# A change to a kernel

A Trainium2 kernel in Tile for eight cores. Each change is traced through the code before it is run; then its result is given, and at the end why.

## The inputs

From the reference program:

~~~python
kernel_name = 'mk_xattn_ffn_d1_seqx_r4_397407'
~~~

The reference program's inputs, by name, type and shape, before any split over the cores:

~~~text
x: bfloat16 [4, 512, 256]
ctx_1024: bfloat16 [4, 512, 256]
mask_BxS2_ff1: bfloat16 [4, 512]
L0_xattn_wq: bfloat16 [256, 256]
L0_xattn_wk: bfloat16 [256, 256]
L0_xattn_wv: bfloat16 [256, 256]
L0_xattn_ln_gamma: bfloat16 [256]
L0_xattn_ln_beta: bfloat16 [256]
L0_xattn_dense_w: bfloat16 [256, 256]
L0_xattn_dense_b: bfloat16 [256]
L0_ffn_gate_w: bfloat16 [8, 256]
L0_ffn_w1: bfloat16 [8, 1024, 256]
L0_ffn_w2: bfloat16 [8, 256, 1024]
~~~

## The kernel

This version passes the check below. Lines that stand in the diff are not repeated here, as marked.

~~~python
import numpy as np
import ml_dtypes
from concourse import mybir, bass
AF = mybir.ActivationFunctionType
OP = mybir.AluOpType
BF = mybir.dt.bfloat16
F32 = mybir.dt.float32
ALL = [list(range(8))]
AX = mybir.AxisListType
CAP = 96
NU = CAP // 16
def input_shard_spec():
    b = ("core_a", "core_b")
    e = ("core_a", "core_b", "hbm")
    return {
        "ctx_1024": (b, "hbm", None),
        "mask_BxS2_ff1": (b, "hbm"),
        "L0_ffn_w1": (e, None, None),
        "L0_ffn_w2": (e, None, None),
    }
def _consts():
    p = np.arange(128)
    blk = (p[:, None] // 16 == p[None, :] // 16).astype(np.float32)
    tri = (p[:, None] < p[None, :]).astype(np.float32)
    iota8 = np.broadcast_to(np.arange(8)[None, :], (128, 8))
    blkq = ((p[:, None] % 32) // 16 == np.arange(32)[None, :] // 16).astype(np.float32)
    iota_ce = np.broadcast_to(np.repeat(np.arange(1, CAP + 1), 8)[None, :], (128, 8 * CAP))
    a, g, m = p // 32, (p // 4) % 8, p % 4
    perm = np.zeros((128, 128))
    perm[p, (m // 2) * 64 + (m % 2) * 32 + g * 4 + a] = 1
    return np.concatenate([blkq, iota8, blk, tri, perm, iota_ce], axis=1).astype(ml_dtypes.bfloat16)
NC1 = 32 + 8 + 3 * 128
def kernel(tc, ins, outs):
    nc = tc.nc
    V, S, G, T, SP = nc.vector, nc.scalar, nc.gpsimd, nc.tensor, nc.sync
    x, ctx, msk = ins["x"], ins["ctx_1024"], ins["mask_BxS2_ff1"]
    wq, wk, wv = ins["L0_xattn_wq"], ins["L0_xattn_wk"], ins["L0_xattn_wv"]
    gam, bet = ins["L0_xattn_ln_gamma"], ins["L0_xattn_ln_beta"]
    dw, db = ins["L0_xattn_dense_w"], ins["L0_xattn_dense_b"]
    gw, w1, w2 = ins["L0_ffn_gate_w"], ins["L0_ffn_w1"], ins["L0_ffn_w2"]
    out = outs[0]
    cd = nc.inline_tensor(_consts(), name="ktable")
    S.preload_act_table_set("natural_log_exp_and_others")
    def rsqrt(out_ap, in_ap, eps, scale=1.0):
        S.activation(out=out_ap, in_=in_ap, func=AF.Ln, scale=scale, bias=eps)
        S.activation(out=out_ap, in_=out_ap, func=AF.Exp, scale=-0.5)
    with (
        tc.sbuf_pool(name="sb", bufs=1) as sb,
        tc.tile_pool(name="wk2", bufs=2) as wp,
        tc.psum_pool(name="ps", bufs=1) as ps,
        tc.manual_schedule(),
    ):
        def tp():
            return ps.tile([128, 1024], BF, name="tp", tag="tp", bufs=2)
        def mm():
            return ps.tile([128, 512], F32, name="mm", tag="mm", bufs=4)
        def sm():
            return ps.tile([128, 512], F32, name="sm", tag="sm", bufs=1)
        cst = sb.tile([128, NC1 + 8 * CAP], BF, name="cst")
        ones = sb.tile([128, 128], BF, name="ones")
        ident_t = sb.tile([128, 128], BF, name="ident")
        pa = sb.tile([128, 128], BF, name="pa")
        pb = sb.tile([128, 128], BF, name="pb")
        warm = sb.tile([128, 512], BF, name="warm")
        ctx_s = sb.tile([128, 2, 256], BF, name="ctx_s")
        x_s = sb.tile([128, 2, 256], BF, name="x_s")
        x_r = sb.tile([128, 2, 256], BF, name="x_r")
        wk_s = sb.tile([128, 2, 256], BF, name="wk_s")
        wv_s = sb.tile([128, 2, 256], BF, name="wv_s")
        wq_s = sb.tile([128, 2, 256], BF, name="wq_s")
        dw_s = sb.tile([128, 2, 256], BF, name="dw_s")
        w1_s = sb.tile([128, 8, 256], BF, name="w1_s")
        w2_s = sb.tile([128, 2, 1024], BF, name="w2_s")
        gw_s = sb.tile([8, 256], BF, name="gw_s")
        msk_s = sb.tile([128, 2], BF, name="msk_s")
        gb = sb.tile([128, 2, 256], BF, name="gb")
# ... lines 77 to 86 stand in the diff
        S.dma_start(out=wv_s[:], in_=wv[:, :].rearrange("(k p) n -> p k n", p=128))
        xv = x[:, :, :].rearrange("(s r) t d -> r t s d", r=2)
        for r in range(2):
            SP.dma_start(out=x_s[r * 64:(r + 1) * 64, :, :], in_=xv[r, bass.ds(pid * 64, 64), :, :])
        SP.dma_start(out=wq_s[:], in_=wq[:, :].rearrange("(k p) n -> p k n", p=128))
        SP.dma_start(out=dw_s[:], in_=dw[:, :].rearrange("(k p) n -> p k n", p=128))
        SP.dma_start(out=gw_s[:], in_=gw[:, :])
        SP.dma_start(out=db_s[:], in_=db[:].unsqueeze(0))
        xrv = x[:, :, :].flatten_outer_dims().rearrange("(g c t m) d -> m g c t d", c=8, t=2, m=2)
        for m in range(2):
            SP.dma_start(out=x_r[m * 64:(m + 1) * 64, :, :], in_=xrv[m, :, pid, :, :])
        SP.dma_start(out=w1_s[:], in_=w1[0, :, :].rearrange("(t p) d -> p t d", p=128))
        SP.dma_start(out=w2_s[:], in_=w2[0, :, :].rearrange("(t p) f -> p t f", p=128))
# ... lines 100 to 110 stand in the diff
        blkq = cst[:, 0:32]
        iota8 = cst[:, 32:40]
        blk = cst[:, 40:168]
        tri = cst[:, 168:296]
        perm = cst[:, 296:424]
        iota_ce = cst[:, NC1:NC1 + 8 * CAP]
        keep_warm(5)
        ctxT = sb.tile([128, 2, 256], BF, name="ctxT")
        for k in range(2):
            p = tp()
# ... lines 121 to 191 stand in the diff
                T.matmul(kvp[:, i * 130:(i + 1) * 130], lhsT=kp[:, j, i * 128:(i + 1) * 128], rhs=vv[:, j, i, :], start=(j == 0 and i == 0), stop=(j == 1), skip_group_check=True)
        kvv = kvp[:, 0:260].rearrange("p (i n) -> p i n", i=2)
        kvt = sb.tile([128, 2, 32], F32, name="kvt")
        kvb = sb.tile([128, 2, 34], BF, name="kvb")
        ks2 = sb.tile([128, 2], F32, name="ks2")
        S.copy(out=ks2[:], in_=kvv[:, :, 129])
        S.copy(out=kvb[:, :, 32:34], in_=kvv[:, :, 128:130])
        for q in range(4):
            r = slice(q * 32, (q + 1) * 32)
            V.tensor_tensor(out=kvt[r, :, :], in0=kvv[r, :, q * 32:(q + 1) * 32], in1=gq[r, 0, :, :], op=OP.mult)
        for i in range(2):
            V.scalar_tensor_tensor(out=kvb[:, i, 0:32], in0=gq[:, 1, i, :], scalar=ks2[:, i:i + 1], in1=kvt[:, i, :], op0=OP.mult, op1=OP.add)
        ekv = sb.tile([128, 8, 68], BF, name="ekv")
        with tc.collective(replica_groups=ALL, shared_outs=[ekv[:]], sems=1) as cc:
            cc.remote_dma_broadcast_einops(ekv[:], kvb[:].rearrange("p i n -> p (i n)"), remote_sem=cc.sems[0], repeat="R p f -> S p R f")
            cc.wait_inc(cc.sems[0], 16, acquire=[ekv[:]])
        gps = sm()
        for g in range(2):
            for i in range(2):
                T.matmul(gps[:, g * 2 + i:g * 2 + i + 1], lhsT=gb[0:1, g, i * 128:(i + 1) * 128], rhs=ones[0:1, 0:1], start=True, stop=True)
        gpf = sb.tile([128, 2, 2], F32, name="gpf")
        stq = sb.tile([128, 2, 6], F32, name="stq")
        mvq = sb.tile([128, 2, 2], F32, name="mvq")
# ... lines 215 to 340 stand in the diff
        rs3 = sb.tile([128, 2], F32, name="rs3")
        st3 = sb.tile([128, 2, 6], F32, name="st3")
        mv3 = sb.tile([128, 2, 2], F32, name="mv3")
# ... lines 344 to 351 stand in the diff
        ixf = sb.tile([128, 2, 2], F32, name="ixf")
# ... lines 353 to 370 stand in the diff
        T.matmul(pp[:, 8:16], lhsT=tri, rhs=mask[:, 1, :], start=False, stop=True)
        V.scalar_tensor_tensor(out=pm[:].rearrange("p t e -> p (t e)"), in0=pp[:, 0:16], scalar=1.0, in1=mask[:].rearrange("p t e -> p (t e)"), op0=OP.add, op1=OP.mult)
        sel = sb.tile([128, 2, 8 * CAP], BF, name="sel")
        for c0, c1 in ((0, 64), (64, CAP)):
            for t in range(2):
                V.tensor_tensor(
                    out=sel[:, t, c0 * 8:c1 * 8].rearrange("p (c e) -> p c e", e=8), in0=iota_ce[:, c0 * 8:c1 * 8].rearrange("p (c e) -> p c e", e=8),
                    in1=pm[:, t, :].unsqueeze(1).broadcast_to([128, c1 - c0, 8]), op=OP.is_equal)
        xsA = sb.tile([128, 8, 2, 64], BF, name="xsA")
        xsB = sb.tile([128, 8, 2, 32], BF, name="xsB")
        xrA = sb.tile([128, 8, 2, 64], BF, name="xrA")
        xrB = sb.tile([128, 8, 2, 32], BF, name="xrB")
        with tc.collective(replica_groups=ALL, shared_outs=[xrA[:], xrB[:]], sems=2) as cc:
            for n, (xs, xr, c0, c1) in enumerate(((xsA, xrA, 0, 64), (xsB, xrB, 64, CAP))):
                w = (c1 - c0) * 8
                for k in range(2):
                    p = mm()
                    for t in range(2):
                        T.matmul(p[:, 0:w], lhsT=xn3[:, t, k * 128:(k + 1) * 128], rhs=sel[:, t, c0 * 8:c1 * 8], start=(t == 0), stop=(t == 1))
                    (V.tensor_copy if k else S.copy)(out=xs[:, :, k, :], in_=p[:, 0:w].rearrange("p (c e) -> p e c", e=8))
                cc.remote_dma_broadcast_einops(
# ... lines 392 to 412 stand in the diff
        og = sb.tile([128, 2, 2, 8], BF, name="og")
        gte = sb.tile([128, 2, 8], BF, name="gte")
        V.tensor_tensor(out=dl[:], in0=mx[:, :, 1], in1=mx[:, :, 0], op=OP.subtract)
        for t in range(2):
            S.activation(out=ee[:, t:t + 1], in_=dl[:, t:t + 1], func=AF.Exp, scale=rs3[:, t:t + 1])
        V.tensor_scalar(out=g1[:, :, 0], in0=ee[:], scalar1=1.0, scalar2=None, op0=OP.add)
        V.reciprocal(out=g1[:, :, 0], in_=g1[:, :, 0])
        V.tensor_tensor(out=g1[:, :, 1], in0=ee[:], in1=g1[:, :, 0], op=OP.mult)
        V.tensor_tensor(
            out=og[:].rearrange("p t s e -> p (t s) e"), in0=oh[:].rearrange("p t s e -> p (t s) e"),
            in1=g1[:].rearrange("p t s -> p (t s)").unsqueeze(2).broadcast_to([128, 4, 8]), op=OP.mult)
        V.tensor_tensor(out=gte[:], in0=og[:, :, 0, :], in1=og[:, :, 1, :], op=OP.add)
        cT = sb.tile([128, 2, NU, 128], BF, name="cT")
        def combine_matrix():
            for t in range(2):
                sw = wp.tile([128, 8 * CAP], BF, name="sw")
                V.tensor_tensor(
                    out=sw[:].rearrange("p (c e) -> p c e", e=8), in0=sel[:, t, :].rearrange("p (c e) -> p c e", e=8),
                    in1=gte[:, t, :].unsqueeze(1).broadcast_to([128, CAP, 8]), op=OP.mult)
                p = tp()
                for u in range(NU):
                    T.transpose(p[:, u * 128:(u + 1) * 128], sw[:, u * 128:(u + 1) * 128], ident)
                S.copy(out=cT[:, t, :, :].rearrange("p u n -> p (u n)"), in_=p[:, 0:NU * 128])
        ys = sb.tile([128, NU, 256], BF, name="ys")
        yr = sb.tile([128, NU, 256], BF, name="yr")
        every = [sb.tile([128, 8, 256], BF, name=f"every{t}") for t in range(2)]
        fin = sb.tile([128, 2, 256], BF, name="fin")
        with tc.collective(replica_groups=ALL, shared_outs=[yr[:], every[0][:], every[1][:]], sems=6) as cc:
            def ret(n, u0, u1):
                cc.remote_dma_broadcast_einops(
                    yr[:, u0:u1, :].rearrange("p u d -> p (u d)"), ys[:, u0:u1, :].rearrange("p u d -> p (u d)"),
                    remote_sem=cc.sems[n], rearrange="R (S c) f -> S (c R) f", sizes={"c": 16})
                cc.wait_inc(cc.sems[n], 16, acquire=[yr[:, u0:u1, :]])
            n = 0
            for xr, u0, u1 in ((xrA, 0, 4), (xrB, 4, NU)):
                nu = u1 - u0
                hT = sb.tile([128, 8, nu, 128], BF, name=f"hT{u0}")
                if u0:
                    combine_matrix()
                for t in range(8):
                    p = mm()
                    for k in range(2):
                        T.matmul(
                            p[:, 0:nu * 128].rearrange("p (u r c) -> p u r c", r=8, c=16), lhsT=w1T[:, k, t * 128:(t + 1) * 128],
                            rhs=xr[:, :, k, :].rearrange("p r (u c) -> p u r c", c=16), start=(k == 0), stop=(k == 1))
                    dst = hT[:, t, :, :].rearrange("p u c -> p (u c)")
                    if t % 2 == 0:
                        S.activation(out=dst, in_=p[:, 0:nu * 128], func=AF.Relu)
                    else:
                        V.tensor_scalar(out=dst, in0=p[:, 0:nu * 128], scalar1=0.0, scalar2=None, op0=OP.max)
                for v in range(nu // 2):
                    p = mm()
                    for s in range(2):
                        for t in range(8):
                            T.matmul(p[:, s * 256:(s + 1) * 256], lhsT=hT[:, t, 2 * v + s, :], rhs=w2T[:, t, :], start=(t == 0), stop=(t == 7))
                        (V.tensor_copy if s else S.copy)(out=ys[:, u0 + 2 * v + s, :], in_=p[:, s * 256:(s + 1) * 256])
                    ret(n, u0 + 2 * v, u0 + 2 * v + 2)
                    n += 1
            ov = out[:, :, :].flatten_outer_dims().rearrange("(g c t m) d -> t m g c d", c=8, t=2, m=2)
            for t in range(2):
                p = mm()
                for u in range(NU):
                    T.matmul(p[:, 0:256], lhsT=cT[:, t, u, :], rhs=yr[:, u, :], start=(u == 0), stop=(u == NU - 1))
                V.tensor_tensor(out=fin[:, t, :], in0=p[:, 0:256], in1=x2[:, t, :], op=OP.add)
                cc.remote_dma_broadcast_einops(every[t][:], fin[:, t, :], remote_sem=cc.sems[n], repeat="R p f -> S p R f")
                cc.wait_inc(cc.sems[n], 16, acquire=[every[t][:]])
                n += 1
                for m in range(2):
                    (SP, S)[m].dma_start(out=ov[t, m], in_=every[t][m * 64:(m + 1) * 64, :, :])
~~~

## The check

Each version is built for the chip and then run in the instruction-level simulator with its race detector on. The run must end, and the outputs must be finite and agree with the reference within bounds. A version can fail by a data race, a semaphore race, a deadlock, NaN or inf, wrong values, a read of memory that it has not written, or a refusal by the build. The simulator fills memory that was never written with NaN and refuses most reads of bytes that still belong to an earlier tile. Tile gives a tile its slot at its first write; tiles of one tag take their slots in the order in which the code first writes them, while other ready work may be reordered; a deadlock over slots is found when the kernel is built.

## Change 1, to the kernel above

~~~diff
--- before.py
+++ after.py
@@ -77,10 +77,10 @@
         db_s = sb.tile([1, 256], BF, name="db_s")
         KVx = sb.tile([128, 4, 2, 128], BF, name="KVx")
         ident = ident_t[:]
-        wps = ps.tile([128, 512], F32, name="wps")
         def keep_warm(n):
+            p = ps.tile([128, 512], F32, name="wt", tag="wt", bufs=1)
             for _ in range(n):
-                T.matmul(wps[:], lhsT=warm[:, 0:128], rhs=warm[:], start=True, stop=True)
+                T.matmul(p[:], lhsT=warm[:, 0:128], rhs=warm[:], start=True, stop=True)
         pid = SP.partition_id()
         S.dma_start(out=ctx_s[:], in_=ctx[0, :, :].rearrange("(p j) d -> p j d", j=2))
         S.dma_start(out=wk_s[:], in_=wk[:, :].rearrange("(k p) n -> p k n", p=128))
@@ -100,11 +100,11 @@
         V.memset(ones[:], 1.0)
         V.memset(warm[:], 0.0)
         V.memset(pb[:], -1.0 / 256)
-        V.memset(KVx[:], 0.0)
         G.affine_select(out=ident, in_=ones[:], pattern=[[-1, 128]], compare_op=OP.is_equal, fill=0.0, base=0, channel_multiplier=1)
+        G.memset(KVx[:], 0.0)
+        G.dma_start(out=msk_s[:], in_=msk[0, :].rearrange("(p j) -> p j", j=2))
         G.dma_start(out=gb[:, 0, :], in_=gam[:].partition_broadcast(128))
         G.dma_start(out=gb[:, 1, :], in_=bet[:].partition_broadcast(128))
-        G.dma_start(out=msk_s[:], in_=msk[0, :].rearrange("(p j) -> p j", j=2))
         G.dma_start(out=cst[:, 0:NC1], in_=cd[:, 0:NC1])
         G.dma_start(out=cst[:, NC1:NC1 + 8 * CAP], in_=cd[:, NC1:NC1 + 8 * CAP])
         V.tensor_tensor(out=pa[:], in0=ident, in1=pb[:], op=OP.add)
@@ -121,71 +121,70 @@
             for j in range(2):
                 T.transpose(p[:, j * 128:(j + 1) * 128], ctx_s[:, j, k * 128:(k + 1) * 128], ident)
             (V.tensor_copy if k else S.copy)(out=ctxT[:, k, :], in_=p[:, 0:256])
+        keep_warm(1)
         em = sb.tile([128, 2], F32, name="em")
         em2 = sb.tile([128, 2], F32, name="em2")
+        kp = sb.tile([128, 2, 256], BF, name="kp")
+        vv = sb.tile([128, 2, 2, 130], BF, name="vv")
+        gq = sb.tile([128, 2, 2, 32], BF, name="gq")
+        stx = sb.tile([128, 2, 6], F32, name="stx")
+        mvx = sb.tile([128, 2, 2], F32, name="mvx")
+        epx = sb.tile([128, 2], F32, name="epx")
         G.tensor_copy(out=em[:], in_=msk_s[:])
         G.tensor_tensor(out=em2[:], in0=em[:], in1=em[:], op=OP.mult)
-        kp = sb.tile([128, 2, 256], BF, name="kp")
-        vv = sb.tile([128, 2, 2, 130], BF, name="vv")
         for j in range(2):
             G.tensor_copy(out=vv[:, j, :, 128:129], in_=em[:, j:j + 1].unsqueeze(1).broadcast_to([128, 2, 1]))
             G.tensor_copy(out=vv[:, j, :, 129:130], in_=em2[:, j:j + 1].unsqueeze(1).broadcast_to([128, 2, 1]))
-        gq = sb.tile([128, 2, 2, 32], BF, name="gq")
         for q in range(4):
             r = slice(q * 32, (q + 1) * 32)
             G.tensor_tensor(
                 out=gq[r, :, :, :].rearrange("p g i n -> p (g i) n"),
                 in0=gb[r, :, :].rearrange("p g (i n) -> p (g i) n", i=2)[:, :, q * 32:(q + 1) * 32],
                 in1=blkq[r, :].unsqueeze(1).broadcast_to([32, 4, 32]), op=OP.mult)
-        pkv = [mm(), mm()]
+        xb = sb.tile([128, 2, 256], BF, name="xb")
+        G.tensor_tensor(out=xb[:], in0=x_r[:], in1=gb[:, 1, :].unsqueeze(1).broadcast_to([128, 2, 256]), op=OP.add)
         st = sb.tile([128, 2, 2, 6], F32, name="stk")
         mv = sb.tile([128, 2, 2, 2], F32, name="mvk")
         rr = sb.tile([128, 2, 2], F32, name="rrk")
         nm = sb.tile([128, 2, 2], F32, name="nmk")
-        for j in range(2):
-            for w, ww in enumerate((wk_s, wv_s)):
-                for k in range(2):
-                    T.matmul(pkv[j][:, w * 256:(w + 1) * 256], lhsT=ctxT[:, k, j * 128:(j + 1) * 128], rhs=ww[:, k, :], start=(k == 0), stop=(k == 1))
-                V.bn_stats(out=st[:, j, w, :], in_=pkv[j][:, w * 256:(w + 1) * 256])
-            for w in range(2):
-                V.bn_aggr(out=mv[:, j, w, :], in_=st[:, j, w, :])
-            if j == 0:
-                rsqrt(rr[:, 0, :], mv[:, 0, :, 1], 1e-6)
+        kts = [sb.tile([128, 256], BF, name=f"kt{j}") for j in range(2)]
+        def project(w, j):
+            p = mm()
+            for k in range(2):
+                T.matmul(p[:, 0:256], lhsT=ctxT[:, k, j * 128:(j + 1) * 128], rhs=(wk_s, wv_s)[w][:, k, :], start=(k == 0), stop=(k == 1))
+            V.bn_stats(out=st[:, w, j, :], in_=p[:, 0:256])
+            V.bn_aggr(out=mv[:, w, j, :], in_=st[:, w, j, :])
+            return p
+        pk = [project(0, j) for j in range(2)]
+        rsqrt(rr[:, 0, :], mv[:, 0, :, 1], 1e-6)
         xT = sb.tile([128, 2, 256], BF, name="xT")
-        p = tp()
+        px = tp()
         for k in range(2):
             for s_ in range(2):
-                T.transpose(p[:, (k * 2 + s_) * 128:(k * 2 + s_ + 1) * 128], x_s[:, s_, k * 128:(k + 1) * 128], ident)
-        S.copy(out=xT[:].rearrange("p k t -> p (k t)"), in_=p[:, 0:512])
-        wqp = mm()
+                T.transpose(px[:, (k * 2 + s_) * 128:(k * 2 + s_ + 1) * 128], x_s[:, s_, k * 128:(k + 1) * 128], ident)
+        pv = [project(1, j) for j in range(2)]
+        V.scalar_tensor_tensor(out=nm[:, 0, :], in0=mv[:, 0, :, 0], scalar=-1.0, in1=rr[:, 0, :], op0=OP.mult, op1=OP.mult)
+        S.activation(out=kts[0][:], in_=pk[0][:, 0:256], func=AF.Identity, scale=rr[:, 0, 0:1], bias=nm[:, 0, 0:1])
+        rsqrt(rr[:, 1, :], mv[:, 1, :, 1], 1e-6)
+        V.tensor_scalar(out=kts[1][:], in0=pk[1][:, 0:256], scalar1=rr[:, 0, 1:2], scalar2=nm[:, 0, 1:2], op0=OP.mult, op1=OP.add)
+        V.tensor_tensor(out=rr[:, 1, :], in0=rr[:, 1, :], in1=em2[:], op=OP.mult)
+        V.tensor_tensor(out=kts[0][:], in0=kts[0][:], in1=gb[:, 0, :], op=OP.mult)
+        V.scalar_tensor_tensor(out=nm[:, 1, :], in0=mv[:, 1, :, 0], scalar=-1.0, in1=rr[:, 1, :], op0=OP.mult, op1=OP.mult)
+        V.tensor_tensor(out=kts[1][:], in0=kts[1][:], in1=gb[:, 0, :], op=OP.mult)
+        for j in range(2):
+            V.tensor_tensor(out=kts[j][:], in0=kts[j][:], in1=gb[:, 1, :], op=OP.add)
+        for j in range(2):
+            V.tensor_scalar(out=kp[:, j, :], in0=kts[j][:], scalar1=0.0, scalar2=1e-6, op0=OP.max, op1=OP.add)
+        for j in range(2):
+            S.activation(out=vv[:, j, :, 0:128], in_=pv[j][:, 0:256].rearrange("p (i n) -> p i n", i=2), func=AF.Identity, scale=rr[:, 1, j:j + 1], bias=nm[:, 1, j:j + 1])
+        wqp = ps.tile([128, 512], F32, name="wqp", tag="tp", bufs=2)
         for i in range(2):
             for k in range(2):
                 T.matmul(wqp[:, i * 256:(i + 1) * 256], lhsT=(pa if i == k else pb)[:], rhs=wq_s[:, k, :], start=(k == 0), stop=(k == 1))
         wq_c = sb.tile([128, 2, 256], BF, name="wq_c")
-        V.tensor_tensor(out=rr[:, 0, 1:2], in0=rr[:, 0, 1:2], in1=em2[:, 0:1], op=OP.mult)
-        V.scalar_tensor_tensor(out=nm[:, 0, :], in0=mv[:, 0, :, 0], scalar=-1.0, in1=rr[:, 0, :], op0=OP.mult, op1=OP.mult)
-        rsqrt(rr[:, 1, :], mv[:, 1, :, 1], 1e-6)
-        kts = [wp.tile([128, 256], BF, name="kt") for _ in range(2)]
-        S.activation(out=kts[0][:], in_=pkv[0][:, 0:256], func=AF.Identity, scale=rr[:, 0, 0:1], bias=nm[:, 0, 0:1])
-        V.tensor_tensor(out=rr[:, 1, 1:2], in0=rr[:, 1, 1:2], in1=em2[:, 1:2], op=OP.mult)
-        V.scalar_tensor_tensor(out=nm[:, 1, :], in0=mv[:, 1, :, 0], scalar=-1.0, in1=rr[:, 1, :], op0=OP.mult, op1=OP.mult)
-        V.tensor_scalar(out=kts[1][:], in0=pkv[1][:, 0:256], scalar1=rr[:, 1, 0:1], scalar2=nm[:, 1, 0:1], op0=OP.mult, op1=OP.add)
-        for g, o in ((0, OP.mult), (1, OP.add)):
-            for j in range(2):
-                V.tensor_tensor(out=kts[j][:], in0=kts[j][:], in1=gb[:, g, :], op=o)
-        for j in range(2):
-            V.tensor_scalar(out=kp[:, j, :], in0=kts[j][:], scalar1=0.0, scalar2=1e-6, op0=OP.max, op1=OP.add)
-        for j in range(2):
-            S.activation(out=vv[:, j, :, 0:128], in_=pkv[j][:, 256:512].rearrange("p (i n) -> p i n", i=2), func=AF.Identity, scale=rr[:, j, 1:2], bias=nm[:, j, 1:2])
-        S.copy(out=wq_c[:].rearrange("p k t -> p (k t)"), in_=wqp[:])
-        stx = sb.tile([128, 2, 6], F32, name="stx")
-        mvx = sb.tile([128, 2, 2], F32, name="mvx")
-        epx = sb.tile([128, 2], F32, name="epx")
-        for s_ in range(2):
-            V.bn_stats(out=stx[:, s_, :], in_=x_s[:, s_, :])
-        for s_ in range(2):
-            V.bn_aggr(out=mvx[:, s_, :], in_=stx[:, s_, :])
-        V.tensor_scalar(out=epx[:], in0=mvx[:, :, 1], scalar1=1e-5, scalar2=1e-6, op0=OP.add, op1=OP.mult)
+        S.copy(out=xT[:].rearrange("p k t -> p (k t)"), in_=px[:, 0:512])
+        V.tensor_copy(out=wq_c[:].rearrange("p k t -> p (k t)"), in_=wqp[:])
+        keep_warm(2)
         kvp = mm()
         for j in range(2):
             for i in range(2):
@@ -215,126 +214,143 @@
         rsq = sb.tile([128, 2], F32, name="rsq")
         nmq = sb.tile([128, 2], F32, name="nmq")
         qn = sb.tile([128, 2, 256], BF, name="qn")
-        qp = mm()
+        rd = sb.tile([128, 2], F32, name="rd")
+        dwc = sb.tile([128, 2, 512], BF, name="dwc")
+        dbc = sb.tile([1, 512], BF, name="dbc")
+        gc = sb.tile([8, 256], BF, name="gc")
+        rg = sb.tile([8, 1], F32, name="rg")
+        rb = sb.tile([1, 1], F32, name="rb")
+        gT = sb.tile([128, 2, 8], BF, name="gT")
+        junk8 = sb.tile([8, 256], BF, name="junk8")
+        qps = [mm(), mm()]
         for s_ in range(2):
             for k in range(2):
-                T.matmul(qp[:, s_ * 256:(s_ + 1) * 256], lhsT=xT[:, k, s_ * 128:(s_ + 1) * 128], rhs=wq_c[:, k, :], start=(k == 0), stop=(k == 1))
-            V.bn_stats(out=stq[:, s_, :], in_=qp[:, s_ * 256:(s_ + 1) * 256])
+                T.matmul(qps[s_][:, 0:256], lhsT=xT[:, k, s_ * 128:(s_ + 1) * 128], rhs=wq_c[:, k, :], start=(k == 0), stop=(k == 1))
+        for s_ in range(2):
+            V.bn_stats(out=stx[:, s_, :], in_=x_s[:, s_, :])
+        for s_ in range(2):
+            V.bn_aggr(out=mvx[:, s_, :], in_=stx[:, s_, :])
+        V.tensor_scalar(out=epx[:], in0=mvx[:, :, 1], scalar1=1e-5, scalar2=1e-6, op0=OP.add, op1=OP.mult)
+        for s_ in range(2):
+            V.bn_stats(out=stq[:, s_, :], in_=qps[s_][:, 0:256])
             V.bn_aggr(out=mvq[:, s_, :], in_=stq[:, s_, :])
+        for k in range(2):
+            junk = wp.tile([128, 256], BF, name="junk")
+            S.activation(out=junk[:], in_=dw_s[:, k, :], func=AF.Copy, scale=1.0 / 256, accum_out=rd[:, k:k + 1])
+        S.copy(out=gpf[:, 0, :], in_=gps[:, 0:2])
+        S.activation(out=gpf[:, 1, :], in_=gps[:, 2:4], func=AF.Copy, bias=1e-6)
         keep_warm(4)
         for s_ in range(2):
             S.activation(out=rsq[:, s_:s_ + 1], in_=mvq[:, s_, 1:2], func=AF.Ln, bias=epx[:, s_:s_ + 1])
         S.activation(out=rsq[:], in_=rsq[:], func=AF.Exp, scale=-0.5)
+        for k in range(2):
+            V.tensor_scalar(out=dwc[:, k, 0:256], in0=dw_s[:, k, :], scalar1=rd[:, k:k + 1], scalar2=None, op0=OP.subtract)
         V.scalar_tensor_tensor(out=nmq[:], in0=mvq[:, :, 0], scalar=-1.0, in1=rsq[:], op0=OP.mult, op1=OP.mult)
-        S.activation(out=qn[:, 0, :], in_=qp[:, 0:256], func=AF.Identity, scale=rsq[:, 0:1], bias=nmq[:, 0:1])
-        V.tensor_scalar(out=qn[:, 1, :], in0=qp[:, 256:512], scalar1=rsq[:, 1:2], scalar2=nmq[:, 1:2], op0=OP.mult, op1=OP.add)
+        S.activation(out=qn[:, 0, :], in_=qps[0][:, 0:256], func=AF.Identity, scale=rsq[:, 0:1], bias=nmq[:, 0:1])
+        V.tensor_scalar(out=qn[:, 1, :], in0=qps[1][:, 0:256], scalar1=rsq[:, 1:2], scalar2=nmq[:, 1:2], op0=OP.mult, op1=OP.add)
+        G.tensor_tensor(out=dwc[:, :, 256:512], in0=dwc[:, :, 0:256], in1=gb[:, 0, :].unsqueeze(1).broadcast_to([128, 2, 256]), op=OP.mult)
         pq = tp()
         for s_ in range(2):
             for i in range(2):
                 T.transpose(pq[:, (i * 2 + s_) * 128:(i * 2 + s_ + 1) * 128], qn[:, s_, i * 128:(i + 1) * 128], ident)
-        S.copy(out=gpf[:, 0, :], in_=gps[:, 0:2])
-        S.activation(out=gpf[:, 1, :], in_=gps[:, 2:4], func=AF.Copy, bias=1e-6)
         zq = sb.tile([128, 16, 4, 2, 4], BF, name="zq")
         q1 = sb.tile([128, 16, 4, 2, 4], BF, name="q1")
         for i in range(2):
             S.activation(
                 out=zq[:].rearrange("p a b h m -> p h b m a")[:, i, :, :, :], in_=pq[:, i * 256:(i + 1) * 256].rearrange("p (b m a) -> p b m a", b=4, m=4),
                 func=AF.Identity, scale=gpf[:, 0, i:i + 1], bias=gpf[:, 1, i:i + 1])
-        V.tensor_scalar(out=q1[:], in0=zq[:], scalar1=1e-6, scalar2=None, op0=OP.max)
-        rd = sb.tile([128, 2], F32, name="rd")
-        dwc = sb.tile([128, 2, 512], BF, name="dwc")
-        dbc = sb.tile([1, 512], BF, name="dbc")
-        gc = sb.tile([8, 256], BF, name="gc")
-        rg = sb.tile([8, 1], F32, name="rg")
-        rb = sb.tile([1, 1], F32, name="rb")
-        xb = sb.tile([128, 2, 256], BF, name="xb")
-        gT = sb.tile([128, 2, 8], BF, name="gT")
-        def prep_act():
-            for k in range(2):
-                junk = wp.tile([128, 256], BF, name="junk")
-                S.activation(out=junk[:], in_=dw_s[:, k, :], func=AF.Copy, scale=1.0 / 256, accum_out=rd[:, k:k + 1])
-            junk8 = sb.tile([8, 256], BF, name="junk8")
-            S.activation(out=junk8[:], in_=gw_s[:], func=AF.Copy, scale=1.0 / 256, accum_out=rg[:])
-            S.activation(out=junk8[0:1, :], in_=db_s[:], func=AF.Copy, scale=1.0 / 256, accum_out=rb[:])
-        def prep_pool():
-            G.tensor_tensor(out=xb[:], in0=x_r[:], in1=gb[:, 1, :].unsqueeze(1).broadcast_to([128, 2, 256]), op=OP.add)
-            G.tensor_tensor(out=dbc[:, 256:512], in0=dbc[:, 0:256], in1=gb[0:1, 0, :], op=OP.mult)
-            G.tensor_tensor(
-                out=dwc[:, :, 256:512], in0=dwc[:, :, 0:256], in1=gb[:, 0, :].unsqueeze(1).broadcast_to([128, 2, 256]), op=OP.mult)
-        def prep_dve():
-            for k in range(2):
-                V.tensor_scalar(out=dwc[:, k, 0:256], in0=dw_s[:, k, :], scalar1=rd[:, k:k + 1], scalar2=None, op0=OP.subtract)
-            V.tensor_scalar(out=dbc[:, 0:256], in0=db_s[:], scalar1=rb[:], scalar2=None, op0=OP.subtract)
-            V.tensor_scalar(out=gc[:], in0=gw_s[:], scalar1=rg[:], scalar2=None, op0=OP.subtract)
-        prep_act()
-        prep_dve()
-        prep_pool()
-        p = tp()
-        for k in range(2):
-            T.transpose(p[:, k * 8:(k + 1) * 8], gc[:, k * 128:(k + 1) * 128], ident[0:8, 0:8])
-        S.copy(out=gT[:].rearrange("p k e -> p (k e)"), in_=p[:, 0:16])
+        w1T = sb.tile([128, 2, 1024], BF, name="w1T")
+        w2T = sb.tile([128, 8, 256], BF, name="w2T")
+        def w_transposes(n):
+            p = ps.tile([128, 1024], BF, name="wt", tag="wt", bufs=1)
+            for t in range(8):
+                src = w1_s[:, t, n * 128:(n + 1) * 128] if n < 2 else w2_s[:, t % 2, ((n - 2) * 4 + t // 2) * 128:((n - 2) * 4 + t // 2 + 1) * 128]
+                T.transpose(p[:, t * 128:(t + 1) * 128], src, ident)
+            return p
+        def w_evac(p, n, h, E):
+            dst = (w1T[:, n, :] if n < 2 else w2T[:, (n - 2) * 4:(n - 1) * 4, :].rearrange("p t d -> p (t d)"))[:, h * 512:(h + 1) * 512]
+            (S.copy if E is S else E.tensor_copy)(out=dst, in_=p[:, h * 512:(h + 1) * 512])
         ek = ekv[:].rearrange("p (b s) (i n) -> p b s i n", b=4, i=2)
         kss = sb.tile([128, 4, 2], F32, name="kss")
-        V.tensor_tensor(out=kss[:], in0=ek[:, :, 0, :, 32], in1=ek[:, :, 1, :, 32], op=OP.add)
         qs = sb.tile([128, 16, 32], BF, name="qs")
-        denp, nump = mm(), mm()
+        denp = [mm(), mm()]
+        nump = mm()
         den = sb.tile([128, 512], F32, name="den")
         att = sb.tile([128, 512], BF, name="att")
         attr = sb.tile([128, 2, 16, 16], BF, name="attr")
         attT = sb.tile([128, 2, 2, 128], BF, name="attT")
-        for h, E in ((0, V), (1, G)):
-            E.tensor_tensor(
+        V.tensor_tensor(out=kss[:], in0=ek[:, :, 0, :, 32], in1=ek[:, :, 1, :, 32], op=OP.add)
+        for q in range(4):
+            r = slice(q * 32, (q + 1) * 32)
+            V.tensor_tensor(out=KVx[r, :, :, q * 32:(q + 1) * 32], in0=ek[r, :, 0, :, 0:32], in1=ek[r, :, 1, :, 0:32], op=OP.add)
+        V.tensor_scalar(out=q1[:], in0=zq[:], scalar1=1e-6, scalar2=None, op0=OP.max)
+        for h in range(2):
+            V.tensor_tensor(
                 out=qs[:, h * 8:(h + 1) * 8, :].rearrange("p a (g m) -> p a g m", m=4),
                 in0=q1[:, h * 8:(h + 1) * 8].rearrange("p a b h m -> p a (b h) m"),
                 in1=kss[:].rearrange("p b h -> p (b h)").unsqueeze(1).unsqueeze(3).broadcast_to([128, 8, 8, 4]), op=OP.mult)
-            T.matmul(denp[:, h * 256:(h + 1) * 256], lhsT=blk, rhs=qs[:, h * 8:(h + 1) * 8, :].rearrange("p a g -> p (a g)"), start=True, stop=True)
-        for h in range(2):
-            hs = slice(h * 256, (h + 1) * 256)
-            S.activation(out=den[:, hs], in_=denp[:, hs], func=AF.Ln, bias=1e-6)
-        for h in range(2):
-            hs = slice(h * 256, (h + 1) * 256)
-            S.activation(out=den[:, hs], in_=den[:, hs], func=AF.Exp, scale=-1.0)
-        for q in range(4):
-            r = slice(q * 32, (q + 1) * 32)
-            V.tensor_tensor(out=KVx[r, :, :, q * 32:(q + 1) * 32], in0=ek[r, :, 0, :, 0:32], in1=ek[r, :, 1, :, 0:32], op=OP.add)
         nv = nump[:].rearrange("p (a b h m) -> p a b h m", a=16, b=4, h=2)
         for b in range(4):
             for i in range(2):
                 T.matmul(nv[:, :, b, i, :], lhsT=KVx[:, b, i, :], rhs=q1[:, :, b, i, :], start=True, stop=True)
-        pt = tp()
+        for h in range(2):
+            T.matmul(denp[h][:, 0:256], lhsT=blk, rhs=qs[:, h * 8:(h + 1) * 8, :].rearrange("p a g -> p (a g)"), start=True, stop=True)
+        S.activation(out=junk8[:], in_=gw_s[:], func=AF.Copy, scale=1.0 / 256, accum_out=rg[:])
+        S.activation(out=junk8[0:1, :], in_=db_s[:], func=AF.Copy, scale=1.0 / 256, accum_out=rb[:])
+        for h in range(2):
+            S.activation(out=den[:, h * 256:(h + 1) * 256], in_=denp[h][:, 0:256], func=AF.Ln, bias=1e-6)
+        for h in range(2):
+            S.activation(out=den[:, h * 256:(h + 1) * 256], in_=den[:, h * 256:(h + 1) * 256], func=AF.Exp, scale=-1.0)
+        wt = w_transposes(0)
+        V.tensor_scalar(out=dbc[:, 0:256], in0=db_s[:], scalar1=rb[:], scalar2=None, op0=OP.subtract)
+        V.tensor_scalar(out=gc[:], in0=gw_s[:], scalar1=rg[:], scalar2=None, op0=OP.subtract)
+        V.tensor_tensor(out=dbc[:, 256:512], in0=dbc[:, 0:256], in1=gb[0:1, 0, :], op=OP.mult)
+        w_evac(wt, 0, 0, V)
+        pt = [tp(), tp()]
         ops = [mm(), mm()]
         for t in range(2):
             T.matmul(ops[t][:], lhsT=ones[0:1, :], rhs=dbc[:], start=True, stop=False)
         for h in range(2):
-            hs = slice(h * 256, (h + 1) * 256)
-            V.tensor_tensor(out=att[:, hs], in0=nump[:, hs], in1=den[:, hs], op=OP.mult)
-            V.transpose(out=attr[:, :, h * 8:(h + 1) * 8, :].rearrange("p h a e -> p a h e"), in_=att[:, hs])
-        keep_warm(3)
-        for h in range(2):
-            hs = slice(h * 256, (h + 1) * 256)
+            V.tensor_tensor(out=att[:, h * 256:(h + 1) * 256], in0=nump[:, h * 256:(h + 1) * 256], in1=den[:, h * 256:(h + 1) * 256], op=OP.mult)
+        for h in range(2):
+            V.transpose(out=attr[:, :, h * 8:(h + 1) * 8, :].rearrange("p h a e -> p a h e"), in_=att[:, h * 256:(h + 1) * 256])
+        w_evac(wt, 0, 1, S)
+        wt = w_transposes(1)
+        w_evac(wt, 1, 0, S)
+        for h in range(2):
             for j in range(2):
-                T.transpose(pt[:, (h * 2 + j) * 128:(h * 2 + j + 1) * 128], attr[:, j, h * 8:(h + 1) * 8, :].rearrange("p a e -> p (a e)"), perm)
+                T.transpose(pt[h][:, j * 128:(j + 1) * 128], attr[:, j, h * 8:(h + 1) * 8, :].rearrange("p a e -> p (a e)"), perm)
             (V.tensor_copy if h else S.copy)(
                 out=attT[:, h, :, :].rearrange("p t (c h) -> p h (t c) ", h=2),
-                in_=pt[:, hs].rearrange("p (h c) -> p h c", h=2))
+                in_=pt[h][:, 0:256].rearrange("p (h c) -> p h c", h=2))
         x2 = sb.tile([128, 2, 256], BF, name="x2")
         x2T = sb.tile([128, 2, 256], BF, name="x2T")
         lp = sm()
         so = sb.tile([128, 2], F32, name="so")
-        p2 = tp()
+        p2 = [tp(), tp()]
         for i in range(2):
             for t in range(2):
                 T.matmul(ops[t][:], lhsT=attT[:, i, t, :], rhs=dwc[:, i, :], start=False, stop=(i == 1))
         for t in range(2):
             junk = wp.tile([128, 256], BF, name="junk")
             S.activation(out=junk[:], in_=ops[t][:, 0:256], func=AF.Square, accum_out=so[:, t:t + 1])
-            rsqrt(so[:, t:t + 1], so[:, t:t + 1], 1e-6, 1.0 / 256)
+        rsqrt(so[:], so[:], 1e-6, 1.0 / 256)
+        w_evac(wt, 1, 1, V)
+        wt = w_transposes(2)
+        w_evac(wt, 2, 0, V)
+        w_evac(wt, 2, 1, V)
+        for t in range(2):
             V.scalar_tensor_tensor(out=x2[:, t, :], in0=ops[t][:, 256:512], scalar=so[:, t:t + 1], in1=xb[:, t, :], op0=OP.mult, op1=OP.add)
-        keep_warm(4)
+        gTp = sm() if False else ps.tile([128, 1024], BF, name="gTp", tag="wt", bufs=1)
+        for k in range(2):
+            T.transpose(gTp[:, k * 8:(k + 1) * 8], gc[:, k * 128:(k + 1) * 128], ident[0:8, 0:8])
+        S.copy(out=gT[:].rearrange("p k e -> p (k e)"), in_=gTp[:, 0:16])
+        wt = w_transposes(3)
         for t in range(2):
             for k in range(2):
-                T.transpose(p2[:, (t * 2 + k) * 128:(t * 2 + k + 1) * 128], x2[:, t, k * 128:(k + 1) * 128], ident)
-            S.copy(out=x2T[:, :, t * 128:(t + 1) * 128], in_=p2[:, t * 256:(t + 1) * 256].rearrange("p (k n) -> p k n", k=2))
+                T.transpose(p2[t][:, k * 128:(k + 1) * 128], x2[:, t, k * 128:(k + 1) * 128], ident)
+            S.copy(out=x2T[:, :, t * 128:(t + 1) * 128], in_=p2[t][:, 0:256].rearrange("p (k n) -> p k n", k=2))
+        for t in range(2):
             for k in range(2):
                 T.matmul(lp[:, t * 8:(t + 1) * 8], lhsT=x2T[:, k, t * 128:(t + 1) * 128], rhs=gT[:, k, :], start=(k == 0), stop=(k == 1))
         xn3 = sb.tile([128, 2, 256], BF, name="xn3")
@@ -344,8 +360,11 @@
         nm3 = sb.tile([128, 2], F32, name="nm3")
         for t in range(2):
             V.bn_stats(out=st3[:, t, :], in_=x2[:, t, :])
+        for t in range(2):
             V.bn_aggr(out=mv3[:, t, :], in_=st3[:, t, :])
         rsqrt(rs3[:], mv3[:, :, 1], 1e-5)
+        w_evac(wt, 3, 0, S)
+        w_evac(wt, 3, 1, V)
         mx = sb.tile([128, 2, 8], F32, name="mx")
         lg = sb.tile([128, 2, 8], F32, name="lg")
         ix = sb.tile([128, 2, 8], mybir.dt.uint32, name="ix")
@@ -353,18 +372,20 @@
         oh = sb.tile([128, 2, 2, 8], BF, name="oh")
         mask = sb.tile([128, 2, 8], BF, name="mask")
         pm = sb.tile([128, 2, 8], BF, name="pm")
-        for t in range(2):
-            V.tensor_copy(out=lg[:, t, :], in_=lp[:, t * 8:(t + 1) * 8])
+        V.tensor_copy(out=lg[:].rearrange("p t e -> p (t e)"), in_=lp[:, 0:16])
+        for t in range(2):
             V.max(out=mx[:, t, :], in_=lg[:, t, :])
+        for t in range(2):
             V.max_index(out=ix[:, t, :], in_max=mx[:, t, :], in_values=lg[:, t, :])
+        V.tensor_copy(out=ixf[:], in_=ix[:, :, 0:2])
         V.scalar_tensor_tensor(out=nm3[:], in0=mv3[:, :, 0], scalar=-1.0, in1=rs3[:], op0=OP.mult, op1=OP.mult)
         for t in range(2):
             S.activation(out=xn3[:, t, :], in_=x2[:, t, :], func=AF.Identity, scale=rs3[:, t:t + 1], bias=nm3[:, t:t + 1])
-        V.tensor_copy(out=ixf[:], in_=ix[:, :, 0:2])
         V.tensor_tensor(
             out=oh[:].rearrange("p t s e -> p (t s) e"), in0=iota8.unsqueeze(1).broadcast_to([128, 4, 8]),
             in1=ixf[:].rearrange("p t s -> p (t s)").unsqueeze(2).broadcast_to([128, 4, 8]), op=OP.is_equal)
         V.tensor_tensor(out=mask[:], in0=oh[:, :, 0, :], in1=oh[:, :, 1, :], op=OP.add)
+        keep_warm(3)
         pp = sm()
         T.matmul(pp[:, 0:8], lhsT=tri, rhs=mask[:, 0, :], start=True, stop=True)
         T.matmul(pp[:, 8:16], lhsT=ones[:], rhs=mask[:, 0, :], start=True, stop=False)
@@ -392,21 +413,7 @@
                     xr[:].rearrange("p r k c -> p r (k c)"), xs[:].rearrange("p r k c -> p r (k c)"),
                     remote_sem=cc.sems[n], rearrange="R p S f -> S p R f")
                 cc.wait_inc(cc.sems[n], 16, acquire=[xr[:]])
-        w1T = sb.tile([128, 2, 1024], BF, name="w1T")
-        for k in range(2):
-            p = tp()
-            for t in range(8):
-                T.transpose(p[:, t * 128:(t + 1) * 128], w1_s[:, t, k * 128:(k + 1) * 128], ident)
-            S.copy(out=w1T[:, k, 0:512], in_=p[:, 0:512])
-            V.tensor_copy(out=w1T[:, k, 512:1024], in_=p[:, 512:1024])
-        w2T = sb.tile([128, 8, 256], BF, name="w2T")
-        for h in range(2):
-            p = tp()
-            for t in range(4):
-                for k in range(2):
-                    T.transpose(p[:, (t * 2 + k) * 128:(t * 2 + k + 1) * 128], w2_s[:, k, (h * 4 + t) * 128:(h * 4 + t + 1) * 128], ident)
-            S.copy(out=w2T[:, h * 4:h * 4 + 2, :].rearrange("p t d -> p (t d)"), in_=p[:, 0:512])
-            V.tensor_copy(out=w2T[:, h * 4 + 2:h * 4 + 4, :].rearrange("p t d -> p (t d)"), in_=p[:, 512:1024])
+        keep_warm(4)
         dl = sb.tile([128, 2], F32, name="dl")
         ee = sb.tile([128, 2], F32, name="ee")
         g1 = sb.tile([128, 2, 2], F32, name="g1")
~~~

### Trace

**Step 1. The diff by hunk.**
- H1: `wps` goes. `keep_warm` takes a fresh tile of PSUM tag `wt`, bufs=1.
- H2: the `KVx` memset moves from V to G, and the `msk_s` DMA moves earlier on G.
- H3: K and V projections become four `mm` tiles; `st`, `mv`, `rr`, `nm` change index order from (j, w) to (w, j); `kts` moves to pool `sb`; `wqp` moves to tag `tp`; `xb` is computed early; the `stx` work leaves.
- H4: `qp` splits into `qps`, `denp` into two, `pt` into two, `p2` into two. Weight transposes come in through `wt`. The prep work is spread out, all of `qs` moves to V, and nump now precedes denp.
- H5: `bn_aggr` is regrouped, with evacuations of wt 3.
- H6: `lg` is copied once, `ixf` moves earlier, and `keep_warm(3)` is added.
- H7: the old weight transposes go and `keep_warm(4)` comes in.

**Step 2. PSUM total.** Before: tp 2, mm 4, sm 1, wps 1, which is 8 banks. After: tp 2, mm 4, sm 1, wt 1, again 8. Each `wt` tile is 512 × 4 or 1024 × 2 bytes, so 2 KiB. `wqp` in `tp` is 512 × 4, also 2 KiB. The expression `sm() if False else ...` never calls `sm`. The total fits.

**Step 3. Does the single `wt` slot ever need to be held twice?** First writes come in this order: warm(5), warm(1), warm(2), warm(4), w0, w1, w2, gTp, w3, warm(3), warm(4). Warm tiles have only TensorE writers, so each is done at its last matmul.
- w0 is read by `w_evac(wt, 0, 0, V)` and `w_evac(wt, 0, 1, S)`, both printed before `wt = w_transposes(1)`.
- w1 is read by `w_evac(wt, 1, 0, S)` and `w_evac(wt, 1, 1, V)`, before w2.
- w2 has two V reads before gTp, and gTp has `S.copy(out=gT...)` before w3.
- w3 is read by S and V before `keep_warm(3)`.

Engine order could still make a cycle. TensorE stops at w1 until S has done `w_evac(0, 1)`; S has only the Ln and Exp of `den` ahead of it, fed by denp matmuls earlier on TensorE. TensorE stops at w2 until V has done `w_evac(1, 1)`; ahead of that on V are `att`, the transposes and the copy of `pt[1]`, all fed by TensorE work before w2. At gTp, V's evacuations of w2 precede the `x2` ops. No cycle forms.

**Step 4. The four `mm` slots.** First writes: pk0, pk1, pv0, pv1, kvp, qps0, qps1, nump, denp0, denp1, ops0, ops1. kvp follows the read of pk0 by `kts[0]`; qps0 follows `kts[1]`; qps1 follows `vv` j=0. nump can have pv1's slot, denp0 kvp's, denp1 qps0's, ops0 qps1's.

ops1 is the suspect: strict rotation would give it nump's slot, and nump is read by `att` after the `ops` matmuls in the text. Would that lock? `att` on V needs `den` (S), nump (earlier TensorE) and V's earlier `w_evac(wt, 0, 0, V)`, whose w0 is also earlier on TensorE. None needs ops1. V's work is therefore ready while ops1 is held, and TensorE only stalls. With a free pool, denp0 is already released by its Ln. Either way there is progress.

**Step 5. The two `tp` slots.** Order: two ctxT tiles, px, wqp, pq, pt0, pt1, p2[0], p2[1]. px and wqp reuse the evacuated ctxT tiles. pq follows the `S.copy` of px into `xT`, which TensorE already needs for qps. pt0 follows the V copy of wqp; pt1 follows both `zq` reads of pq. p2 follows the copies of `pt` into `attT`, which the `ops` matmuls need. For `sm`, gps is read into `gpf` before lp, and lp into `lg` before pp.

**Step 6. Index swap.** `project(w, j)` writes `st[:, w, j, :]` and `mv[:, w, j, :]`. For w=0, `rr[:, 0, :]` holds both j; `kts[0]` takes `rr[:, 0, 0:1]` and `kts[1]` takes `rr[:, 0, 1:2]`. For w=1, `rr[:, 1, :]` times `em2[:]` pairs j with em2 column j, as the old `rr[:, j, 1:2]` with `em2[:, j:j+1]` did. `nm[:, 1, :]` follows the scaling, as before. `vv` uses `rr[:, 1, j:j + 1]` and `pv[j]`. The result is the same arithmetic.

**Step 7. Weight layout.** n=0, t=0: `w1_s[:, 0, 0:128]` to columns 0:128 of `w1T[:, 0]`. n=1, t=7: `w1_s[:, 7, 128:256]` to 896:1024 of `w1T[:, 1]`. n=2, t=3: `w2_s[:, 1, 128:256]` to columns 384:512, which is `w2T[:, 1, 128:256]`; the old code put k=1, t=1 at (1·2+1)·128 = 384. n=3, t=7: `w2_s[:, 1, 896:1024]` to `w2T[:, 7, 128:256]`. All eight half evacuations appear: (0: V, S), (1: S, V), (2: V, V), (3: S, V).

**Step 8. PSUM bits and collisions.** ops0 and ops1 stay open with `stop=False` while w1 and `pt` are transposed. The Trainium skill's PSUM page confines a `first_mm` clear to the 2 KiB bank written, and those transposes sit in other tiles' banks. wqp and lp close one group before starting the next. S and V both read the `wt` bank, and a collision of two reads is an error by that same page; both touch one tile, and Tile serializes same-bank pairs within a tensor, so no unordered pair remains.

**Step 9. Who writes first?** `KVx` is zeroed by G before V fills the blocks. `em` follows the `msk_s` DMA. `xb` reads `x_r` and `gb`, both loaded above. `stx` and `epx` are filled before `bias=epx[...]`. `rd` precedes `dwc`'s subtraction, and G's product follows that. `rg` and `rb` are accumulated before `gc` and `dbc`; both halves of `dbc` precede `rhs=dbc[:]`. `gpf` precedes `zq`; `q1` and `KVx` precede the nump matmuls; `gT` precedes lp. Tile carries the semaphores for each of these.

**Step 10. Operand legality and values.** The new G work is an SBUF memset, so GpSimd never touches PSUM. V's `dbc` product has both inputs at partition 0. The `KVx` adds keep both inputs on one quadrant. `wq_c` is narrowed from PSUM into SBUF, not the reverse. `rsqrt(so[:], ...)` runs after both accumulators. `pt[h][:, 0:256]` is the old slice `h*256` onward. The single `lg` copy has 16 columns on both sides.

**Step 11. Removed names.** `pkv`, `wps`, the `prep_*` functions and `hs` have no remaining printed use; `w1T` and `w2T` now exist earlier than `combine_matrix` and the FFN. Collective waits are untouched.

**Step 12. Weighing.** Nothing found leads to a failure. The riskiest new access is the one-slot `wt` tile, rewritten by `wt = w_transposes(2)`; `w_evac(wt, 1, 1, V)` just above closes it. Next is ops1 against nump, where `att` needs nothing from ops. The forecast is a pass, with remaining risk in slot handling at build.

Verdict before the run: it passes the check (chance of passing: 88 in 100).

### Result

The version passed the check.

## Why change 1 passed

A near version deadlocked:

~~~text
concourse.bass_interp.DeadlockException: Deadlock detected!
Tile wt_491 (needed by I-492, InstMatmult from kernel.py::83) is waiting for a slot of tag 'wt' (without tag= or offset=, a tile's tag is its name) of pool 'ps' (bufs=1); all of that tag's slots are held by wt_443.
If the tiles on a line above must be live at the same time, raise bufs= for their tag or give some of them another tag.
Core 0, ins I-493, InstMatmult from kernel.py::83 deadlocked waiting for instruction I-492, InstMatmult from kernel.py::83 to start in instruction I-493
[cut]
~~~

From that version to this one:

~~~diff
--- before.py
+++ after.py
@@ -364,4 +364,6 @@
             V.bn_aggr(out=mv3[:, t, :], in_=st3[:, t, :])
         rsqrt(rs3[:], mv3[:, :, 1], 1e-5)
+        w_evac(wt, 3, 0, S)
+        w_evac(wt, 3, 1, V)
         mx = sb.tile([128, 2, 8], F32, name="mx")
         lg = sb.tile([128, 2, 8], F32, name="lg")
@@ -412,6 +414,4 @@
                     remote_sem=cc.sems[n], rearrange="R p S f -> S p R f")
                 cc.wait_inc(cc.sems[n], 16, acquire=[xr[:]])
-        w_evac(wt, 3, 0, S)
-        w_evac(wt, 3, 1, V)
         keep_warm(4)
         dl = sb.tile([128, 2], F32, name="dl")
~~~

The tightest place is PSUM tag `wt` with `bufs=1`. Eleven tiles pass through it in turn, and each can start only when every access to the one before is done. The tile of `wt = w_transposes(3)` keeps the slot until `w_evac(wt, 3, 0, S)` and `w_evac(wt, 3, 1, V)` have read it. Here both stand right after `rsqrt(rs3[:], mv3[:, :, 1], 1e-5)`, ahead of `keep_warm(3)`, and wait on nothing that TensorE does later.

The near version had both lines after the dispatch collective. Its message says wt_491 waits for a slot of tag 'wt' held by wt_443; line 83, which it names, is the matmul in `keep_warm`, so these are the tile of `keep_warm(3)` and the tile of w3: no other new `wt` tile falls between w3 and the late evacuations, the only lines that differ. The cycle then is: `keep_warm(3)` stops TensorE, so the `pp` matmuls behind it do not run. V's `pm` and `sel` and the `xs` copies on S and V wait for them. The evacuations sit behind those copies in the S and V queues, so the slot is never freed.

The message gives the slot rule, and the code's order decides the case. A deadlock over slots is found when the kernel is built, so that version gave no outputs to compare.

On a chip. No chip run of this version is shown, and a pass in the simulator leaves that open.

The trace in hindsight. Step 3 decided it: it lists the first writes of `wt` in order and puts the readers of w3 before `keep_warm(3)`, the very order that the near version broke. Its cycle test stops at gTp, however, and does not follow TensorE through `keep_warm(3)` and `pp`.

Step 3 has one false count: "S has only the Ln and Exp of `den` ahead of it". The two `junk8` activations also stand there on S, after the denp matmuls in the text. They read `gw_s` and `db_s`, loaded by DMA, so no cycle follows.

Step 12 named `w_transposes(2)` as the riskiest access, while the near run failed over a later `wt` tile. The pass settles the doubts over ops1 against nump and the slots at build.

To carry over. When, under `tc.manual_schedule()`, weight transposes share a one-slot PSUM tag with warm-up matmuls, check that each tile's last evacuation stands in its engine's queue before any work that depends on TensorE instructions behind the next write of that tag.
